# Label-conditioned LoRA projection followed by a length-masked state-space convolution

A Trainium2 kernel in raw Bass, and a series of changes to it. Each change is traced through the code, then its result is given.

The tensor engine first forms the LoRA product that the vector engine adds to the weights, in chunks of 128 rows, and then multiplies groups of four heads by them. Groups 0 to 5 are multiplied directly, and groups 6 and 7 go together through seven combined block products; after that each of the 32 heads is convolved with its own kernel. `act` rounds operands into float32r high parts and copies results out of PSUM, the vector engine forms most of the low parts, the sums and the final `copy_predicated` merge, and the Pool engine and the DMA queues supply the rest. Dependences between engines are waits on counted semaphores, and so are many of those inside an engine's chains.

## The inputs

The reference program's inputs, by name, type and shape:

~~~text
x: float32 [128, 32, 512]
itok_B_0_2: int32 [128]
itok_B_78_3631: int32 [128]
L0_cond_W: float32 [512, 512]
L0_cond_lora_A: float32 [5, 512, 32]
L0_cond_lora_B_w: float32 [512, 32]
L1_cond_log_dt: float32 [32]
L1_cond_C: float32 [32, 64, 2]
L1_cond_log_A_real: float32 [32, 64]
L1_cond_A_imag: float32 [32, 64]
L1_cond_D: float32 [32]
~~~

## The kernel

This version passes the check below. Parts that the changes do not touch are left out, as marked.

~~~python
from contextlib import ExitStack
import math
import concourse.bass as bass
from concourse import mybir
F32 = mybir.dt.float32
F32R = mybir.dt.float32r
BF16 = mybir.dt.bfloat16
I32 = mybir.dt.int32
ALU = mybir.AluOpType
ACT = mybir.ActivationFunctionType
P = 128
H = 32
L = 512
CH = L // P
NLAB = 5
RANK = 32
LOW = (NLAB - 1) * RANK
LORA_SCALING = 0.5
NST = 64
LB = 32
LA = L // LB
HG = P // LA
NG = H // HG
PADK = P + L
GH = 4
GROUPS = H // GH
HALF = L // 2
RAW, TR, XR, LEAD = 4, 5, 4, 3
WARM = 7
ACT_KGEN, DVE_KGEN, PE_KGEN = 3, 3, 5
PAIRS = (6,)
FIRST = PAIRS[0]
ROUND = 1.5 * 2.0 ** 23
LN2_HI = 0.693145751953125
LN2_LO = 1.42860682030941723e-6
def conditioned_residual(nc, xt, idx, wt, a_lab, ab, log_dt, ssm, d_skip, out):
    ctx = ExitStack()
    with ctx:
        def sb(name, shape, dt=F32):
            return ctx.enter_context(nc.sbuf_tensor(name, shape, dt))
        def ps(name, shape):
            return ctx.enter_context(nc.psum_tensor(name, shape, F32))
        def sem(name):
            return ctx.enter_context(nc.semaphore(name))
# ... lines 45 to 60 left out
        with ExitStack() as starting:
            a_raw = starting.enter_context(nc.sbuf_tensor("a_raw", [P, CH, NLAB, RANK], F32))
            a_diff = starting.enter_context(nc.sbuf_tensor("a_diff", [P, CH, LOW], F32))
            ab_raw = starting.enter_context(nc.sbuf_tensor("ab_raw", [P, P + L], F32))
            warm = starting.enter_context(nc.sbuf_tensor("warm", [P, L], BF16))
            idx_i = starting.enter_context(nc.sbuf_tensor("idx_i", [P, 2, P], I32))
# ... lines 67 to 95 left out
        NQ, NP = H * LB, H * LA
        Q_AT, U_AT, V_AT, S_AT = 0, NQ, NQ + NP, NQ + 2 * NP
        zeros = sb("zeros", [H, P])
        with ExitStack() as early:
            phase = early.enter_context(nc.sbuf_tensor("phase", [P, NQ + 2 * NP + 2 * H], F32))
            fac_hi = early.enter_context(nc.sbuf_tensor("fac_hi", [P, NQ + NP], F32R))
            fac_lo = early.enter_context(nc.sbuf_tensor("fac_lo", [P, NQ + NP], F32R))
# ... lines 103 to 106 left out
        with ExitStack() as early:
            whole = early.enter_context(nc.sbuf_tensor("whole", [P, NQ + 2 * NP + 2 * H], F32))
            mag = early.enter_context(nc.sbuf_tensor("mag", [P, NQ + NP], F32))
# ... lines 110 to 112 left out
        k_pad = nc.dram_tensor("k_pad", (H, PADK), F32).ap()
# ... lines 114 to 189 left out
        def f32(ap):
            return ap.bitcast(F32)
        def chunk_order(g):
            return (2, 3, 0, 1) if g == 0 else (0, 1, 2, 3)
        def y_bank(g, d):
            return k_pst[:, d, :] if g == 1 and d < 2 else y_ps[:, d, :]
        def cols(c):
            return slice(c * P, (c + 1) * P)
        def heads_of(g):
            return slice(GH * g, GH * g + GH)
        def buf_of(g):
            return slice(GH * (g % 2), GH * (g % 2) + GH)
        def split_count(g):
            return CH + 2 * g
        def w_parts(c):
            return ((1, slice(0, HALF)), (2, slice(HALF, L))) if c == 0 else ((c + 2, slice(0, L)),)
        LAST = H - 1
# ... lines 207 to 212 left out
        def raw_of(i, name):
            heads = heads_of(PAIRS[i] + (name in ("T3", "X12", "X22", "T2")))
            return x_all[:, heads, fst if name in ("X11", "T1", "X12", "T3") else snd]
        def in_ring(t, at):
            return t[:, at:at + 2, :].rearrange("p s (h c) -> p (s h) c", c=HALF)
# ... lines 218 to 226 left out
        def hi_of(i, name):
            return place[places[i][name]][0]
        def lo_of(i, name):
            return place[places[i][name]][1]
# ... lines 231 to 235 left out
        def hi_at(i, name):
            return 7 * i + op_order.index(name) + 1
        def lo_at(i, name):
            return 7 * i + op_order.index(name) + 1
        def sum_at(i, name):
            return 4 * i + sum_order.index(name) + 1
        def m_at(i, name, banks=2):
            return 14 * i + 2 * m_order.index(name) + banks
        def mix_at(i, name, banks=2):
            return 10 * i + 2 * mix_order.index(name) + banks
        def ring_user(at):
            i = len(PAIRS) - 1
            return m_at(i, next(used_by[name] for name in used_by if places[i][name] == at))
# ... lines 249 to 252 left out
        def _(sp):
            def load_x(g):
                sp.dma_start(x_all[:, heads_of(g), :], xt[:, heads_of(g), :]).then_inc(x_load[g - 1], 16)
            sp.dma_start(ab_raw[0:RANK, :], ab[0:RANK, :]).then_inc(ab_load[0], 16)
            sp.dma_start(ab_raw[RANK:P, :], ab[RANK:P, :]).then_inc(ab_load[1], 16)
            for c in range(1, CH):
                sp.dma_start(w_raw[:, c, :], wt[cols(c), :]).then_inc(w_load[c], 16)
                if c == 1:
                    sp.wait_ge(ab_load[1], 16)
                sp.dma_start(x_all[:, 0:GH, cols(c)], xt[:, 0:GH, cols(c)]).then_inc(x0_load[c], 16)
                if c == 2:
# ... lines 264 to 283 left out
            def load_t(k):
                if k >= RAW:
                    sp.wait_ge(t_lo_done, k - RAW + 1)
                window = bass.AP(k_pad.tensor, k * PADK, [[1, P], [1, L]])
                sp.dma_start(t_raw[:, k % RAW, :], window).then_inc(t_load[k % RAW], 16)
            sp.wait_ge(s_lo_done, 4)
            AHEAD = RAW + TR - 2
# ... lines 291 to 297 left out
            sp.wait_ge(o_done, H)
            sp.dma_start(out[:, LAST, HALF:L], x_all[:, LAST, HALF:L]).then_inc(out_stored, 16)
            sp.wait_ge(o_done, H + 1)
            sp.dma_start(out[:, LAST, 0:HALF], x_all[:, LAST, 0:HALF]).then_inc(out_stored, 16)
            sp.wait_ge(out_stored, 16 * (H + 1))
        @block.gpsimd
        def _(pool):
            own = [0]
            def step(ins):
                own[0] += 1
                ins.then_inc(pool_own, 1)
                pool.wait_ge(pool_own, own[0])
# ... lines 310 to 331 left out
            def ts(o, i, s1, s2, op0, op1):
                step(g.tensor_scalar(o, i, s1, s2, op0, op1))
            def tt(o, a, b, op):
                step(g.tensor_tensor(o, a, b, op))
# ... lines 336 to 362 left out
            T = [tmp[:, i, :] for i in range(12)]
# ... lines 364 to 399 left out
                pool.wait_ge(t_hi_done, k + 1)
                if k >= TR:
                    pool.wait_ge(y2_done, k - TR + 1)
                g.tensor_tensor(t_lo[:, k % TR, :], t_raw[:, k % RAW, ::-1], f32(t_hi[:, k % TR, :]),
                                ALU.subtract).then_inc(t_lo_done, 1)
        @block.scalar
        def _(act):
            s = nc.scalar
            def split_chunk_hi(c):
                act.wait_ge(x0_load[c], 16)
                s.copy(x_hi[:, 0:GH, cols(c)], x_all[:, 0:GH, cols(c)]).then_inc(x_hi_done, 1)
                for n, o in w_parts(c):
                    if n == 1:
                        continue
                    act.wait_ge(w_sum, n)
                    s.copy(w_hi[:, c, o], w_raw[:, c, o]).then_inc(w_hi_done, 1)
            act.dma_start(w_raw[:, 0, :], wt[cols(0), :]).then_inc(w_load[0], 16)
            act.dma_start(x_all[:, 0:GH, cols(0)], xt[:, 0:GH, cols(0)]).then_inc(x0_load[0], 16)
            for c in range(CH):
                split_chunk_hi(c)
            act.wait_ge(a_diffed, 1)
            s.copy(a_hi[:], a_diff[:]).then_inc(a_hi_done, 1)
            act.wait_ge(ab_load[0], 16)
            act.wait_ge(ab_load[1], 16)
            s.mul(b_stack[:], ab_raw[0:3 * RANK, P:P + L], LORA_SCALING).then_inc(b_hi_done, 1)
            def split_x_hi(g, pair):
                act.wait_ge(x_load[g - 1], 16)
                if g >= 2:
                    act.wait_ge(x_used, g - 1)
                b, h = GH * (g % 2) + 2 * pair, GH * g + 2 * pair
                s.copy(x_hi[:, b:b + 2, :], x_all[:, h:h + 2, :]).then_inc(x_hi_done, 1)
            def stack_low(g):
                act.wait_ge(low_read, (NLAB - 1) * (g + 1))
                if g - 2 >= FIRST:
                    act.wait_ge(m_done, m_at((g - 2 - FIRST) // 2, "M4" if g in PAIRS else "M3"))
                elif g >= 2:
                    act.wait_ge(y_done, CH * (g - 1))
                sel = low_sel[:].rearrange("r h b -> r (h b)")
                s.copy(low_stack[0:RANK, g % 2, :], sel).then_inc(lowst_hi, 1)
                s.copy(low_stack[2 * RANK:3 * RANK, g % 2, :], sel).then_inc(lowst_hi2, 1)
            def evict(g, i):
                act.wait_ge(y_done, CH * g + i + 1)
                d = chunk_order(g)[i]
                s.copy(x_all[:, heads_of(g), cols(d)], y_bank(g, d).rearrange("p (h b) -> p h b", b=P))\
                    .then_inc(y_read, 1)
            def split_xs_hi(h):
                if h < GH * FIRST:
                    act.wait_ge(y_read, CH * (h // GH + 1))
                else:
                    i = (h // GH - FIRST) // 2
                    act.wait_ge(alpha_read, 4 * i + 4)
                    act.wait_ge(mixed, mix_at(i, "C21"))
                if h < XR:
                    act.wait_ge(m_done, ring_user("R0" if h < 2 else "R1"))
                else:
                    act.wait_ge(y2_done, h - XR + 1)
                s.copy(xs_hi[:, h % XR, :], x_all[:, h, :]).then_inc(xs_hi_done, 1)
            def split_t_hi(k):
                act.wait_ge(t_load[k % RAW], 16 * (k // RAW + 1))
                if k >= TR:
                    act.wait_ge(y2_done, k - TR + 1)
                s.copy(t_hi[:, k % TR, :], t_raw[:, k % RAW, ::-1]).then_inc(t_hi_done, 1)
            def ahead(h):
                if h + LEAD < H:
                    split_t_hi(h + LEAD)
                    split_xs_hi(h + LEAD)
            def split_op_hi(i, name):
                if name in sum_order:
                    act.wait_ge(x_sum, sum_at(i, name))
                if i > 0:
                    act.wait_ge(m_done, m_at(i - 1, used_by[follows[name]]))
                elif name in sum_order:
                    act.wait_ge(x_used, FIRST - (name in ("T3", "T2")))
                s.copy(hi_of(i, name), raw_of(i, name)).then_inc(op_hi_done, 1)
            def k_functions():
                act.wait_ge(k_args, 1)
                s.activation(half_a[:], half_a[:], ACT.Tanh).then_inc(k_funcs, 1)
                s.activation(mag[:], mag[:], ACT.Exp).then_inc(k_funcs, 1)
                s.activation(phase[:], phase[:], ACT.Sin, scale=2.0 * math.pi).then_inc(k_funcs, 1)
            def k_factors_hi():
                act.wait_ge(k_factors, 1)
                s.copy(fac_hi[:], phase[:, 0:NQ + NP]).then_inc(k_fac_hi, 1)
            def copy_k():
                act.wait_ge(k_product, 1)
                s.copy(k_sb[:], k_ps).then_inc(k_copied, 1)
            for g in range(FIRST):
                if g == 0:
                    split_x_hi(1, 0)
                    split_x_hi(1, 1)
                elif 1 < g < FIRST - 1:
                    split_x_hi(g + 1, 0)
                    split_x_hi(g + 1, 1)
                if g == 2:
                    for n in range(3):
                        act.wait_ge(s_sum, 4)
                        s.copy(s_high[n], s_raw[n]).then_inc(s_hi_done, 1)
                    act.wait_ge(x_load[FIRST - 1], 16)
                    split_op_hi(0, "X11")
                    act.wait_ge(a_summed, 1)
                    s.copy(a_sum_hi[:], a_sum).then_inc(a_sum_hi_done, 1)
                    act.wait_ge(b_diffed, 1)
                    s.mul(b_diff[:], ab_raw[0:3 * RANK, P:P + HALF], LORA_SCALING).then_inc(b_diff_hi_done, 1)
                if g == 3:
                    act.wait_ge(x_load[FIRST], 16)
                    act.wait_ge(a_sum_lo_done, 1)
                    act.wait_ge(b_diff_lo_done, 1)
                    split_op_hi(0, "X22")
                    split_op_hi(0, "X21")
                if g == FIRST - 1:
                    split_op_hi(0, "T3")
                    split_op_hi(0, "T2")
                if g != 1:
                    stack_low(g)
                if g == 0:
                    split_x_hi(2, 0)
                    split_x_hi(2, 1)
                    stack_low(1)
                evict(g, 0)
                evict(g, 1)
                if g == ACT_KGEN:
                    k_functions()
                if g == PE_KGEN:
                    k_factors_hi()
                evict(g, 2)
                if g == FIRST - 1:
                    split_op_hi(0, "T4")
                    split_op_hi(0, "T1")
                evict(g, 3)
            for i, g in enumerate(PAIRS):
                heads_a = heads_of(g)
                if i == 0:
                    s.copy(s_high[3], s_raw[3]).then_inc(s_hi_done, 1)
                copy_k()
                stack_low(g)
                act.wait_ge(op_lo_done, lo_at(i, "T4"))
                for d in range(2):
                    act.wait_ge(m_done, m_at(i, "M1", d + 1))
                    s.copy(x_all[:, heads_a, cols(2 + d)], alpha[d].rearrange("p (h b) -> p h b", b=P))\
                        .then_inc(alpha_read, 1)
                    if d == 0:
                        stack_low(g + 1)
                for h in range(LEAD):
                    split_t_hi(h)
                    if h < 2:
                        split_xs_hi(h)
                act.wait_ge(op_lo_done, lo_at(i, "T1"))
                for d in range(2):
                    act.wait_ge(m_done, m_at(i, "M2", d + 1))
                    s.copy(x_all[:, heads_a, cols(d)], alpha[d].rearrange("p (h b) -> p h b", b=P))\
                        .then_inc(alpha_read, 1)
            for h in range(2, LEAD):
                split_xs_hi(h)
            for h in range(H):
                ahead(h)
        @block.tensor
        def _(pe):
            mm = nc.tensor.matmul
            pe.wait_ge(warm_zero, 1)
            for _ in range(WARM):
                mm(low_ps[:, 0, :], warm[:, 0:P], warm[:], start=True, stop=True)
            pe.wait_ge(consts, 2)
            for c in range(CH):
                mm(fold_ps[c][:, cols(c)], ident[:], ident2[:], start=True, stop=False, skip_group_check=True)
            def fold(out, c, o, start):
                r = slice(RANK * c, RANK * c + RANK)
                mm(out[:, o], ab_raw[r, 0:P], ab_raw[r, P + o.start:P + o.stop], start=start, stop=True,
                   skip_group_check=True).then_inc(folded, 1)
            pe.wait_ge(ab_load[0], 16)
            fold(fold_ps[0], 0, slice(0, HALF), False)
            pe.wait_ge(ab_load[1], 16)
            for c in range(1, CH):
                fold(fold_ps[c], c, slice(0, L), False)
            fold(y_ps[:, CH - 1, :], 0, slice(HALF, L), True)
            def moving(t, g, c):
                return t[:, buf_of(g), cols(c)]
            def by_head(o):
                return o.rearrange("p (h b) -> p h b", b=P)
            def low(g, c):
                o = by_head(low_ps[:, g % 2, :])
                mm(o, a_hi[:, c, :], moving(x_hi, g, c), start=(c == 0), stop=False)
                mm(o, a_lo[:, c, :], moving(x_hi, g, c), start=False, stop=False)
                return mm(o, a_hi[:, c, :], moving(x_lo, g, c), start=False, stop=(c == CH - 1))
            def base(g, d, c):
                o = by_head(y_bank(g, d))
                mm(o, w_hi[:, c, cols(d)], moving(x_hi, g, c), start=(c == 0), stop=False, skip_group_check=True)
                mm(o, w_lo[:, c, cols(d)], moving(x_hi, g, c), start=False, stop=False, skip_group_check=True)
                return mm(o, w_hi[:, c, cols(d)], moving(x_lo, g, c), start=False, stop=False, skip_group_check=True)
            def times_b(g, d):
                pe.wait_ge(lowst_hi2, g + 1)
                pe.wait_ge(lowst_lo, g + 1)
                mm(y_bank(g, d), b_stack[:, cols(d)], low_stack[:, g % 2, :], start=False, stop=True,
                   skip_group_check=True).then_inc(y_done, 1)
            def chunk_hi(c):
                pe.wait_ge(x_hi_done, c + 1)
                for d in range(CH):
                    if c > 0 or d % 2 == 0:
                        pe.wait_ge(w_hi_done, c + 2 if c > 0 else d // 2 + 1)
                    mm(by_head(y_ps[:, d, :]), w_hi[:, c, cols(d)], moving(x_hi, 0, c), start=(c == 0), stop=False,
                       skip_group_check=True)
                pe.wait_ge(x_lo_done, c + 1)
                for d in range(CH):
                    mm(by_head(y_ps[:, d, :]), w_hi[:, c, cols(d)], moving(x_lo, 0, c), start=False, stop=False,
                       skip_group_check=True)
            def chunk_lo(c):
                pe.wait_ge(w_lo_done, c + 1)
                for d in range(CH):
                    last = mm(by_head(y_ps[:, d, :]), w_lo[:, c, cols(d)], moving(x_hi, 0, c), start=False, stop=False,
                              skip_group_check=True)
                return last
            def low_group(g):
                pe.wait_ge(x_hi_done, split_count(g))
                pe.wait_ge(x_lo_done, split_count(g))
                if g >= 2:
                    pe.wait_ge(low_read, (NLAB - 1) * (g - 1))
                for c in range(CH):
                    last = low(g, c)
                last.then_inc(low_done, 1)
            def base_of(g, d):
                if g == 2 and d < 2:
                    pe.wait_ge(y_read, chunk_order(0).index(d) + 1)
                elif g == 1 and d >= 2:
                    pe.wait_ge(y_read, chunk_order(0).index(d) + 1)
                elif g > 1:
                    pe.wait_ge(y_read, CH * (g - 1) + d + 1)
                for c in range(CH):
                    last = base(g, d, c)
                return last
            def k_matmuls():
                pe.wait_ge(k_fac_hi, 1)
                pe.wait_ge(k_fac_lo, 1)
                pe.wait_ge(y_read, CH + 2)
                for n in range(NG):
                    o = k_ps[:, n, :]
                    rows = slice(NQ + n * HG * LA, NQ + (n + 1) * HG * LA)
                    at = slice(n * HG * LB, (n + 1) * HG * LB)
                    mm(o, fac_hi[:, rows], fac_hi[:, at], start=True, stop=False, skip_group_check=True)
                    mm(o, fac_lo[:, rows], fac_hi[:, at], start=False, stop=False, skip_group_check=True)
                    last = mm(o, fac_hi[:, rows], fac_lo[:, at], start=False, stop=True, skip_group_check=True)
                last.then_inc(k_product, 1)
            def blocks(o, h, lag, first, n, ends):
                b, u = h % XR, h % TR
                x = slice((first - lag) * P, (first - lag + n) * P)
                mm(o, t_hi[:, u, cols(lag)], xs_hi[:, b, x], start=(lag == 0), stop=False, skip_group_check=True)
                mm(o, t_lo[:, u, cols(lag)], xs_hi[:, b, x], start=False, stop=False, skip_group_check=True)
                return mm(o, t_hi[:, u, cols(lag)], xs_lo[:, b, x], start=False, stop=ends, skip_group_check=True)
            def wait_head(h):
                pe.wait_ge(xs_hi_done, h + 1)
                pe.wait_ge(xs_lo_done, h + 1)
                pe.wait_ge(t_hi_done, h + 1)
                pe.wait_ge(t_lo_done, h + 1)
                if h >= 2:
                    pe.wait_ge(o_done, h - 1)
            def pass2(h):
                wait_head(h)
                o, b, u = y2_ps[h % 2], h % XR, h % TR
                near, far = cols(0), cols(CH - 1)
                for t, x in ((t_hi, xs_hi), (t_lo, xs_hi), (t_hi, xs_lo)):
                    mm(o, t[:, u, near], x[:, b, :], start=(t is t_hi and x is xs_hi), stop=False, skip_group_check=True)
                    mm(o[:, far], t[:, u, far], x[:, b, near], start=False, stop=False, skip_group_check=True)
                for lag in (1, 2):
                    last = blocks(o[:, lag * P:L], h, lag, lag, CH - lag, lag == 2)
                last.then_inc(y2_done, 1)
            for c in range(CH - 1):
                chunk_hi(c)
                chunk_lo(c)
            chunk_hi(CH - 1)
            pe.wait_ge(a_hi_done, 1)
            pe.wait_ge(a_lo_done, 1)
            pe.wait_ge(x_hi_done, CH)
            pe.wait_ge(x_lo_done, CH)
            pe.wait_ge(w_sum, CH + 1)
            for c in range(CH):
                last = low(0, c)
            last.then_inc(low_done, 1)
            chunk_lo(CH - 1).then_inc(x_used, 1)
            low_group(1)
            base_of(1, 0)
            base_of(1, 1)
            pe.wait_ge(b_hi_done, 1)
            pe.wait_ge(b_lo_done, 1)
            for d in chunk_order(0):
                times_b(0, d)
            base_of(1, 2)
            base_of(1, 3).then_inc(x_used, 1)
            for d in range(CH):
                times_b(1, d)
            for g in range(2, FIRST):
                low_group(g)
                base_of(g, 0)
# ... lines 689 to 692 left out
                times_b(g, 2)
                base_of(g, 3).then_inc(x_used, 1)
                times_b(g, 3)
            def three(o, wh, wl, x, xl, start, stop):
                mm(o, wh, x, start=start, stop=False, skip_group_check=True)
                mm(o, wl, x, start=False, stop=False, skip_group_check=True)
                return mm(o, wh, xl, start=False, stop=stop, skip_group_check=True)
            def low_of(g, first, stop, wh, wl, i, name):
                o = by_head(low_ps[:, g % 2, :])
                for c in range(2):
                    last = three(o, wh[:, c, :], wl[:, c, :], hi_of(i, name)[:, :, cols(c)],
                                 lo_of(i, name)[:, :, cols(c)], first and c == 0, stop and c == 1)
                return last
            def product(o, d, wh, wl, i, name, start):
                for c in range(2):
                    last = three(by_head(o[d]), wh[:, c, cols(d)], wl[:, c, cols(d)], hi_of(i, name)[:, :, cols(c)],
                                 lo_of(i, name)[:, :, cols(c)], start and c == 0, False)
                return last
            def plus_b(o, d, b, g):
                return mm(o[d], b, low_stack[:, g % 2, :], start=False, stop=True, skip_group_check=True)
            def wait_op(i, name):
                pe.wait_ge(op_hi_done, hi_at(i, name))
                pe.wait_ge(op_lo_done, lo_at(i, name))
            def wait_low(g):
                pe.wait_ge(lowst_hi2, g + 1)
                pe.wait_ge(lowst_lo, g + 1)
# ... lines 719 to 721 left out
            def pair(i):
                g = PAIRS[i]
                wait_op(i, "X21")
                pe.wait_ge(low_read, (NLAB - 1) * (g - 1))
                low_of(g, True, False, a_hi[:, 0:2, :], a_lo[:, 0:2, :], i, "X11")
                low_of(g, False, True, a_hi[:, 2:4, :], a_lo[:, 2:4, :], i, "X21").then_inc(low_done, 1)
                wait_op(i, "X22")
                if i == 0:
                    pe.wait_ge(a_sum_hi_done, 1)
                    pe.wait_ge(a_sum_lo_done, 1)
                pe.wait_ge(low_read, (NLAB - 1) * g)
                low_of(g + 1, True, False, a_sum_hi[:], a_sum_lo[:], i, "X22")
                wait_op(i, "T3")
                low_of(g + 1, False, True, a_hi[:, 0:2, :], a_lo[:, 0:2, :], i, "T3").then_inc(low_done, 1)
                k_matmuls()
                wait_op(i, "T2")
                pe.wait_ge(s_hi_done, 3)
                pe.wait_ge(s_lo_done, 3)
                for d in range(2):
                    if i > 0:
                        pe.wait_ge(mixed, mix_at(i - 1, "C21", d + 1))
                    else:
                        pe.wait_ge(y_read, CH * (FIRST - 1) + d + 1)
                    product(beta, d, s_high[1], s_low[1], i, "T2", True).then_inc(m_done, 1)
                pe.wait_ge(k_copied, 1)
                for d in range(2):
                    product(alpha, d, w11_hi, w11_lo, i, "X11", True).then_inc(m_done, 1)
                wait_op(i, "T1")
                for d in range(2):
                    if i > 0:
                        pe.wait_ge(mixed, mix_at(i - 1, "C12", d + 1))
                    else:
                        pe.wait_ge(y_read, CH * (FIRST - 1) + d + 3)
                    product(gamma, d, s_high[0], s_low[0], i, "T1", True)
                    if d == 0:
                        wait_low(g + 1)
                    plus_b(gamma, d, b_stack[:, cols(2 + d)], g + 1).then_inc(m_done, 1)
                for d in range(2):
                    pe.wait_ge(mixed, mix_at(i, "U2", d + 1))
                    product(beta, d, s_high[2], s_low[2], i, "T3", False).then_inc(m_done, 1)
                for d in range(2):
                    pe.wait_ge(alpha_read, 4 * i + d + 1)
                    product(alpha, d, w12_hi, w12_lo, i, "X21", False)
                    plus_b(alpha, d, b_stack[:, cols(d)], g).then_inc(m_done, 1)
                if i == 0:
                    pe.wait_ge(s_hi_done, 4)
                    pe.wait_ge(s_lo_done, 4)
                    pe.wait_ge(b_diff_hi_done, 1)
                    pe.wait_ge(b_diff_lo_done, 1)
                for d in range(2):
                    pe.wait_ge(mixed, mix_at(i, "C22", d + 1))
                    product(gamma, d, s_high[3], s_low[3], i, "X22", False)
                    plus_b(gamma, d, b_diff[:, cols(d)], g + 1).then_inc(m_done, 1)
                for d in range(2):
                    pe.wait_ge(mixed, mix_at(i, "U3", d + 1))
                    product(beta, d, w22_hi, w22_lo, i, "T4", False)
                    plus_b(beta, d, b_stack[:, cols(2 + d)], g).then_inc(m_done, 1)
            for i in range(len(PAIRS)):
                pair(i)
            for h in range(LAST):
                if h < 2:
                    pe.wait_ge(alpha_read, 4 * len(PAIRS) - 1 + h)
                pass2(h)
            wait_head(LAST)
# ... lines 786 to 790 left out
            for lag in range(2):
                last = blocks(y2_ps[0][:, lag * P:HALF], LAST, lag, lag, 2 - lag, lag == 1)
            last.then_inc(y2_done, 1)
        @block.vector
        def _(dve):
            v = nc.vector
            own = [0]
            def step(ins):
                own[0] += 1
                ins.then_inc(dve_own, 1)
                dve.wait_ge(dve_own, own[0])
            def split_chunk(c):
                dve.wait_ge(folded, c + 1)
                dve.wait_ge(w_load[c], 16)
                for n, o in w_parts(c):
                    if n == 2:
                        dve.wait_ge(folded, CH + 1)
                    out = y_ps[:, CH - 1, :] if n == 2 else fold_ps[c]
                    v.scalar_tensor_tensor(w_raw[:, c, o], out[:, o], LORA_SCALING, w_raw[:, c, o],
                                           ALU.mult, ALU.add).then_inc(w_sum, 1)
                    if n == 1:
                        dve.wait_ge(w_sum, 1)
                        v.tensor_copy(w_hi[:, c, o], w_raw[:, c, o]).then_inc(w_hi_done, 1)
                        dve.wait_ge(w_hi_done, 1)
                dve.wait_ge(x_hi_done, c + 1)
                v.tensor_tensor(x_lo[:, 0:GH, cols(c)], x_all[:, 0:GH, cols(c)],
                                f32(x_hi[:, 0:GH, cols(c)]), ALU.subtract).then_inc(x_lo_done, 1)
                dve.wait_ge(w_hi_done, c + 2)
                v.tensor_tensor(w_lo[:, c, :], w_raw[:, c, :], f32(w_hi[:, c, :]), ALU.subtract)\
                    .then_inc(w_lo_done, 1)
            v.memset(warm[:], 0.0).then_inc(warm_zero, 1)
            mid, lo = slice(RANK, 2 * RANK), slice(2 * RANK, 3 * RANK)
            for c in range(CH):
                split_chunk(c)
                if c == 2:
                    dve.wait_ge(a_load, 16)
# ... lines 827 to 831 left out
            dve.wait_ge(b_hi_done, 1)
            v.scalar_tensor_tensor(b_stack[lo, :], ab_raw[lo, P:P + L], LORA_SCALING, f32(b_stack[lo, :]),
                                   ALU.mult, ALU.subtract).then_inc(b_lo_done, 1)
            dve.wait_ge(a_lo_done, 1)
            v.tensor_tensor(a_sum, a_diff[:, 0:2, :], a_diff[:, 2:4, :], ALU.add).then_inc(a_summed, 1)
            dve.wait_ge(b_lo_done, 1)
            v.tensor_tensor(ab_raw[0:3 * RANK, P:P + HALF], ab_raw[0:3 * RANK, P:P + HALF],
                            ab_raw[0:3 * RANK, P + HALF:P + L], ALU.subtract).then_inc(b_diffed, 1)
            dve.wait_ge(idx_load, 16)
            dve.wait_ge(consts, 5)
# ... lines 842 to 847 left out
            def split_x_lo(g, pair):
                dve.wait_ge(x_hi_done, split_count(g - 1) + pair + 1)
                b, h = GH * (g % 2) + 2 * pair, GH * g + 2 * pair
                v.tensor_tensor(x_lo[:, b:b + 2, :], x_all[:, h:h + 2, :], f32(x_hi[:, b:b + 2, :]),
                                ALU.subtract).then_inc(x_lo_done, 1)
# ... lines 853 to 868 left out
            def split_xs_lo(h):
                dve.wait_ge(xs_hi_done, h + 1)
                v.tensor_tensor(xs_lo[:, h % XR, :], x_all[:, h, :], f32(xs_hi[:, h % XR, :]),
                                ALU.subtract).then_inc(xs_lo_done, 1)
            def ts(o, i, s1, s2, op0, op1):
                step(v.tensor_scalar(o, i, s1, s2, op0, op1))
            def tt(o, a, b, op):
                step(v.tensor_tensor(o, a, b, op))
            def outer(o, col, ramp, n):
                tt(o.rearrange("p (h n) -> p h n", n=n), col.unsqueeze(2).to_broadcast([P, H, n]),
                   ramp.unsqueeze(1).to_broadcast([P, H, n]), ALU.mult)
            def k_phases():
                dve.wait_ge(k_base, 1)
                outer(phase[:, Q_AT:U_AT], turns[:], ramp_b[:], LB)
                outer(phase[:, U_AT:V_AT], turns[:], ramp_a[:], LA)
                ts(phase[:, V_AT:S_AT], phase[:, U_AT:V_AT], shift[:, 1:2], 1.0, ALU.add, ALU.mult)
                ts(phase[:, Q_AT:V_AT], phase[:, Q_AT:V_AT], shift[:, 0:1], 1.0, ALU.add, ALU.mult)
                ts(phase[:, S_AT:S_AT + H], turns[:], 0.5, 0.0, ALU.mult, ALU.add)
                ts(phase[:, S_AT + H:], turns[:], 1.0, 0.0, ALU.mult, ALU.add)
            def k_wraps():
                ts(whole[:], phase[:], 1.0, ROUND, ALU.mult, ALU.add)
                ts(whole[:], whole[:], 1.0, -ROUND, ALU.mult, ALU.add)
                tt(phase[:], phase[:], whole[:], ALU.subtract)
                outer(mag[:, 0:NQ], re_dta[:], ramp_b[:], LB)
                own[0] += 1
                v.tensor_tensor(mag[:, NQ:NQ + NP].rearrange("p (h n) -> p h n", n=LA),
                                re_dta[:].unsqueeze(2).to_broadcast([P, H, LA]),
                                ramp_a[:].unsqueeze(1).to_broadcast([P, H, LA]), ALU.mult).then_inc(dve_own, 1)
                dve.wait_ge(dve_own, own[0])
                v.nop().then_inc(k_args, 1)
            def k_reciprocal():
                dve.wait_ge(k_den, 1)
                v.reciprocal(recip[:], tmp[:, 2, :]).then_inc(k_recip, 1)
            def k_scale():
                dve.wait_ge(k_gains, 1)
                q, cu, cv = phase[:, Q_AT:U_AT], phase[:, U_AT:V_AT], phase[:, V_AT:S_AT]
                def by_head(o, col):
                    o = o.rearrange("p (h n) -> p h n", n=LA)
                    tt(o, o, col.unsqueeze(2).to_broadcast([P, H, LA]), ALU.mult)
                tt(q, q, mag[:, 0:NQ], ALU.mult)
                tt(cu, cu, mag[:, NQ:NQ + NP], ALU.mult)
                tt(cv, cv, mag[:, NQ:NQ + NP], ALU.mult)
                by_head(cu, tmp[:, 9, :])
                by_head(cv, tmp[:, 10, :])
                v.tensor_tensor(cu, cu, cv, ALU.add).then_inc(k_factors, 1)
            mask = len_mask[:].rearrange("p d b -> p (d b)")
            def merge(h):
                if h + LEAD < H:
                    split_xs_lo(h + LEAD)
                dve.wait_ge(y2_done, h + 1)
                v.copy_predicated(x_all[:, h, :], mask, y2_ps[h % 2]).then_inc(o_done, 1)
            def split_op_lo(i, name):
                dve.wait_ge(op_hi_done, hi_at(i, name))
                v.tensor_tensor(lo_of(i, name), raw_of(i, name), f32(hi_of(i, name)), ALU.subtract)\
                    .then_inc(op_lo_done, 1)
            def k_factors_lo():
                dve.wait_ge(k_fac_hi, 1)
                v.tensor_tensor(fac_lo[:], phase[:, 0:NQ + NP], f32(fac_hi[:]), ALU.subtract).then_inc(k_fac_lo, 1)
            def length_mask():
                for d in range(CH):
                    step(v.tensor_scalar(len_mask[:, d, :], len_f, l_iota[:, d:d + 1], None, ALU.is_gt))
            def sum_w():
                dve.wait_ge(w_hi_done, CH + 1)
                dve.wait_ge(w_lo_done, CH)
                v.tensor_tensor(w22, w21, w22, ALU.add).then_inc(s_sum, 1)
                dve.wait_ge(s_sum, 1)
                v.tensor_tensor(w21, w21, w11, ALU.subtract).then_inc(s_sum, 1)
                dve.wait_ge(s_sum, 2)
                v.tensor_tensor(w11, w22, w11, ALU.subtract).then_inc(s_sum, 1)
                dve.wait_ge(s_sum, 3)
                v.tensor_tensor(w12, w12, w11, ALU.subtract).then_inc(s_sum, 1)
            def split_s_lo(n):
                dve.wait_ge(s_hi_done, n + 1)
                v.tensor_tensor(s_low[n], s_raw[n], f32(s_high[n]), ALU.subtract).then_inc(s_lo_done, 1)
            def sum_x(i, name):
                x11, x12, x21, x22 = [raw_of(i, part) for part in ("X11", "X12", "X21", "X22")]
                o, p, q, split = {"T1": (x11, x12, x11, "X11"), "T3": (x12, x12, x22, "X11"),
                                  "T2": (x22, x22, x11, "X22"), "T4": (x21, x21, x22, "X21")}[name]
                dve.wait_ge(op_lo_done, lo_at(i, split))
                if name != "T1":
                    dve.wait_ge(x_sum, sum_at(i, name) - 1)
                v.tensor_tensor(o, p, q, ALU.subtract).then_inc(x_sum, 1)
            for g in range(FIRST):
                if g == 0:
                    split_x_lo(1, 0)
                    split_x_lo(1, 1)
                select_low(g)
                if g == 1:
                    split_x_lo(2, 1)
                elif 1 < g < FIRST - 1:
                    split_x_lo(g + 1, 0)
                    split_x_lo(g + 1, 1)
# ... lines 961 to 963 left out
                if g == 2:
                    dve.wait_ge(a_sum_hi_done, 1)
                    v.tensor_tensor(a_sum_lo[:], a_sum, f32(a_sum_hi[:]), ALU.subtract).then_inc(a_sum_lo_done, 1)
                    dve.wait_ge(b_diff_hi_done, 1)
                    v.scalar_tensor_tensor(b_diff[lo, :], ab_raw[lo, P:P + HALF], LORA_SCALING, f32(b_diff[lo, :]),
                                           ALU.mult, ALU.subtract).then_inc(b_diff_lo_done, 1)
                    k_wraps()
                if g == DVE_KGEN:
                    for name in ("X11", "X22", "X21"):
                        split_op_lo(0, name)
                    for n in range(3):
                        split_s_lo(n)
                    k_reciprocal()
                if g == DVE_KGEN + 1:
                    for name in sum_order:
                        sum_x(0, name)
                if g == FIRST - 1:
                    k_scale()
                    split_op_lo(0, "T3")
                    split_op_lo(0, "T2")
                    k_factors_lo()
            for i, g in enumerate(PAIRS):
                a, b = heads_of(g), heads_of(g + 1)
                def mix(d, o, p, bank, m):
                    dve.wait_ge(m_done, m_at(i, m, d + 1))
                    v.tensor_tensor(o, p, bank[d].rearrange("p (h b) -> p h b", b=P), ALU.add).then_inc(mixed, 1)
                split_op_lo(i, "T4")
                split_op_lo(i, "T1")
                select_low(g)
                select_low(g + 1)
                if i == 0:
                    split_s_lo(3)
                for d in range(2):
                    dve.wait_ge(alpha_read, 4 * i + d + 1)
                    mix(d, x_all[:, b, cols(d)], x_all[:, a, cols(2 + d)], beta, "M6")
                for d in range(2):
                    mix(d, x_all[:, b, cols(2 + d)], x_all[:, a, cols(2 + d)], beta, "M7")
                if i == 0:
                    length_mask()
                for d in range(2):
                    dve.wait_ge(mixed, mix_at(i, "U3", d + 1))
                    u3 = x_all[:, b, cols(2 + d)]
                    mix(d, u3, u3, gamma, "M5")
                for h in range(2):
                    split_xs_lo(h)
                for d in range(2):
                    u2 = x_all[:, b, cols(d)]
                    mix(d, u2, u2, gamma, "M3")
                for d in range(2):
                    m1 = x_all[:, a, cols(2 + d)]
                    mix(d, m1, m1, beta, "M4")
            for h in range(2, LEAD):
                split_xs_lo(h)
            for h in range(LAST):
                merge(h)
            for n, c in enumerate((slice(HALF, L), slice(0, HALF))):
                dve.wait_ge(y2_done, H + n)
                v.copy_predicated(x_all[:, LAST, c], mask[:, c], y2_ps[1 - n][:, c]).then_inc(o_done, 1)
def kernel(x, itok_B_0_2, itok_B_78_3631, L0_cond_W, L0_cond_lora_A, L0_cond_lora_B_w,
# ... lines 1023 to 1026 left out
    C = np.asarray(L1_cond_C)
    ssm = np.stack([np.asarray(L1_cond_log_A_real).T, np.asarray(L1_cond_A_imag).T,
                    C[:, :, 0].T, C[:, :, 1].T], axis=1)
    A = np.asarray(L0_cond_lora_A)
    arrays = {
# ... lines 1032 to 1035 left out
        "ab": np.concatenate([A[0].reshape(CH, P, RANK).transpose(0, 2, 1).reshape(CH * RANK, P),
                              np.tile(np.asarray(L0_cond_lora_B_w).T, (CH, 1))], axis=1),
# ... lines 1038 to 1043 left out
    args = [nc.dram_tensor(k, v.shape, mybir.dt.from_np(v.dtype), kind="ExternalInput").ap()
            for k, v in arrays.items()]
    out = nc.dram_tensor("out_0", (P, H, L), F32, kind="ExternalOutput").ap()
# ... lines 1047 to 1050 left out
~~~

## The check

Each version is built for the chip and then run in the instruction-level simulator with its race detector on. The run must end, and the outputs must be finite and agree with the reference within bounds. A version can fail by a data race (a PSUM bank conflict among them), a semaphore race, a deadlock, NaN or inf, wrong values, a read of memory that it has not written, or a refusal by the build. The simulator fills memory that was never written with NaN and refuses most reads of bytes that still belong to an earlier tile.

## Change 1, to the kernel above

~~~diff
--- before.py
+++ after.py
@@ -409,8 +409,6 @@
                 act.wait_ge(x0_load[c], 16)
                 s.copy(x_hi[:, 0:GH, cols(c)], x_all[:, 0:GH, cols(c)]).then_inc(x_hi_done, 1)
                 for n, o in w_parts(c):
-                    if n == 1:
-                        continue
                     act.wait_ge(w_sum, n)
                     s.copy(w_hi[:, c, o], w_raw[:, c, o]).then_inc(w_hi_done, 1)
             act.dma_start(w_raw[:, 0, :], wt[cols(0), :]).then_inc(w_load[0], 16)
@@ -495,21 +493,21 @@
                         s.copy(s_high[n], s_raw[n]).then_inc(s_hi_done, 1)
                     act.wait_ge(x_load[FIRST - 1], 16)
                     split_op_hi(0, "X11")
+                    split_op_hi(0, "X21")
                     act.wait_ge(a_summed, 1)
                     s.copy(a_sum_hi[:], a_sum).then_inc(a_sum_hi_done, 1)
                     act.wait_ge(b_diffed, 1)
                     s.mul(b_diff[:], ab_raw[0:3 * RANK, P:P + HALF], LORA_SCALING).then_inc(b_diff_hi_done, 1)
-                if g == 3:
-                    act.wait_ge(x_load[FIRST], 16)
-                    act.wait_ge(a_sum_lo_done, 1)
-                    act.wait_ge(b_diff_lo_done, 1)
-                    split_op_hi(0, "X22")
-                    split_op_hi(0, "X21")
                 if g == FIRST - 1:
                     split_op_hi(0, "T3")
                     split_op_hi(0, "T2")
                 if g != 1:
                     stack_low(g)
+                if g == 2:
+                    act.wait_ge(x_load[FIRST], 16)
+                    act.wait_ge(a_sum_lo_done, 1)
+                    act.wait_ge(b_diff_lo_done, 1)
+                    split_op_hi(0, "X22")
                 if g == 0:
                     split_x_hi(2, 0)
                     split_x_hi(2, 1)
@@ -521,9 +519,8 @@
                 if g == PE_KGEN:
                     k_factors_hi()
                 evict(g, 2)
-                if g == FIRST - 1:
-                    split_op_hi(0, "T4")
-                    split_op_hi(0, "T1")
+                if g == PE_KGEN:
+                    copy_k()
                 evict(g, 3)
             for i, g in enumerate(PAIRS):
                 heads_a = heads_of(g)
@@ -560,16 +557,14 @@
             pe.wait_ge(consts, 2)
             for c in range(CH):
                 mm(fold_ps[c][:, cols(c)], ident[:], ident2[:], start=True, stop=False, skip_group_check=True)
-            def fold(out, c, o, start):
+            for c in range(CH):
+                if c < 2:
+                    pe.wait_ge(ab_load[c], 16)
                 r = slice(RANK * c, RANK * c + RANK)
-                mm(out[:, o], ab_raw[r, 0:P], ab_raw[r, P + o.start:P + o.stop], start=start, stop=True,
+                mm(fold_ps[c], ab_raw[r, 0:P], ab_raw[r, P:P + L], start=False, stop=True,
                    skip_group_check=True).then_inc(folded, 1)
-            pe.wait_ge(ab_load[0], 16)
-            fold(fold_ps[0], 0, slice(0, HALF), False)
-            pe.wait_ge(ab_load[1], 16)
-            for c in range(1, CH):
-                fold(fold_ps[c], c, slice(0, L), False)
-            fold(y_ps[:, CH - 1, :], 0, slice(HALF, L), True)
+            for _ in range(2):
+                mm(y_ps[:, CH - 1, :], warm[:, 0:P], warm[:], start=True, stop=True)
             def moving(t, g, c):
                 return t[:, buf_of(g), cols(c)]
             def by_head(o):
@@ -589,7 +584,7 @@
                 pe.wait_ge(lowst_lo, g + 1)
                 mm(y_bank(g, d), b_stack[:, cols(d)], low_stack[:, g % 2, :], start=False, stop=True,
                    skip_group_check=True).then_inc(y_done, 1)
-            def chunk_hi(c):
+            def chunk(c):
                 pe.wait_ge(x_hi_done, c + 1)
                 for d in range(CH):
                     if c > 0 or d % 2 == 0:
@@ -600,7 +595,6 @@
                 for d in range(CH):
                     mm(by_head(y_ps[:, d, :]), w_hi[:, c, cols(d)], moving(x_lo, 0, c), start=False, stop=False,
                        skip_group_check=True)
-            def chunk_lo(c):
                 pe.wait_ge(w_lo_done, c + 1)
                 for d in range(CH):
                     last = mm(by_head(y_ps[:, d, :]), w_lo[:, c, cols(d)], moving(x_hi, 0, c), start=False, stop=False,
@@ -659,10 +653,9 @@
                 for lag in (1, 2):
                     last = blocks(o[:, lag * P:L], h, lag, lag, CH - lag, lag == 2)
                 last.then_inc(y2_done, 1)
-            for c in range(CH - 1):
-                chunk_hi(c)
-                chunk_lo(c)
-            chunk_hi(CH - 1)
+            chunk(0)
+            chunk(1)
+            chunk(2)
             pe.wait_ge(a_hi_done, 1)
             pe.wait_ge(a_lo_done, 1)
             pe.wait_ge(x_hi_done, CH)
@@ -671,7 +664,7 @@
             for c in range(CH):
                 last = low(0, c)
             last.then_inc(low_done, 1)
-            chunk_lo(CH - 1).then_inc(x_used, 1)
+            chunk(3).then_inc(x_used, 1)
             low_group(1)
             base_of(1, 0)
             base_of(1, 1)
@@ -802,16 +795,9 @@
             def split_chunk(c):
                 dve.wait_ge(folded, c + 1)
                 dve.wait_ge(w_load[c], 16)
-                for n, o in w_parts(c):
-                    if n == 2:
-                        dve.wait_ge(folded, CH + 1)
-                    out = y_ps[:, CH - 1, :] if n == 2 else fold_ps[c]
-                    v.scalar_tensor_tensor(w_raw[:, c, o], out[:, o], LORA_SCALING, w_raw[:, c, o],
+                for _, o in w_parts(c):
+                    v.scalar_tensor_tensor(w_raw[:, c, o], fold_ps[c][:, o], LORA_SCALING, w_raw[:, c, o],
                                            ALU.mult, ALU.add).then_inc(w_sum, 1)
-                    if n == 1:
-                        dve.wait_ge(w_sum, 1)
-                        v.tensor_copy(w_hi[:, c, o], w_raw[:, c, o]).then_inc(w_hi_done, 1)
-                        dve.wait_ge(w_hi_done, 1)
                 dve.wait_ge(x_hi_done, c + 1)
                 v.tensor_tensor(x_lo[:, 0:GH, cols(c)], x_all[:, 0:GH, cols(c)],
                                 f32(x_hi[:, 0:GH, cols(c)]), ALU.subtract).then_inc(x_lo_done, 1)
@@ -982,6 +968,7 @@
                     split_op_lo(0, "T3")
                     split_op_lo(0, "T2")
                     k_factors_lo()
+                    length_mask()
             for i, g in enumerate(PAIRS):
                 a, b = heads_of(g), heads_of(g + 1)
                 def mix(d, o, p, bank, m):
@@ -998,8 +985,6 @@
                     mix(d, x_all[:, b, cols(d)], x_all[:, a, cols(2 + d)], beta, "M6")
                 for d in range(2):
                     mix(d, x_all[:, b, cols(2 + d)], x_all[:, a, cols(2 + d)], beta, "M7")
-                if i == 0:
-                    length_mask()
                 for d in range(2):
                     dve.wait_ge(mixed, mix_at(i, "U3", d + 1))
                     u3 = x_all[:, b, cols(2 + d)]
~~~

The change moves the `w_hi` copy of chunk 0's first half to `act`, folds whole chunks, merges the chunk matmuls, moves `length_mask`, and rearranges the `split_op_hi` and `copy_k` calls. Two things are to be checked: whether the `op_hi_done` counts from `hi_at` match the order in which `X21` and `X22` are copied, and whether `T4` and `T1` are copied before `split_op_lo` waits for them.

`act` now copies `X11`, `X21` and `X22` in group 2, raising `op_hi_done` to 3. The vector engine splits them in group 3, behind `split_x_lo(4, 1)`, which waits for `x_hi_done` at 12. That increment belongs to `split_x_hi(4, 1)`, queued on `act` behind all three, and ScalarE's queue is strict FIFO (the Trainium skill, "TensorE: Matmul & The Clock Gate"). The swapped order does no harm there.

Both calls for `T4` and `T1` are deleted and none is added. Seven names take counts 1 to 7, but `op_hi_done` stops at 5, so the vector engine's splits of these two would wait forever.

Something else comes first. `copy_k()` is added under `g == PE_KGEN`, and the call in the pair loop stays, so `k_sb` is written twice. Both writes wait only for `k_product` at 1. Between them `evict(5, 3)` waits for `y_done`, raised before `k_matmuls`, and the `s_high[3]` copy waits for nothing. No wait orders the second write after the first. `act` reaches it before its own wait on `op_lo_done`, so the race precedes the standstill.

Verdict: it fails with a data race.

Result: the version failed with a data race.

~~~text
RaceCondition: Single-core race (core 0)
WRITE(k_sb) without proper synchronization with prior op WRITE(k_sb) which is Activation instruction #73, but this WRITE is only synchronized with Activation instructions through #71.
Prior Instruction I-618 : ACT TensorCopy wait:S[k_product]>=1 out=[dt.float32@k_sb_set:[[1024, 128], [1, 1024]]] in=[dt.float32@k_ps_set:[[1024, 128], [1, 1024]]]  update:S[k_copied]++1
Current Instruction I-623 : ACT TensorCopy wait:S[k_product]>=1 out=[dt.float32@k_sb_set:[[1024, 128], [1, 1024]]] in=[dt.float32@k_ps_set:[[1024, 128], [1, 1024]]]  update:S[k_copied]++1
~~~

## Change 2, to the kernel above

This one passes the check and is taken as given; a later change starts from it.

~~~diff
--- before.py
+++ after.py
@@ -409,8 +409,6 @@
                 act.wait_ge(x0_load[c], 16)
                 s.copy(x_hi[:, 0:GH, cols(c)], x_all[:, 0:GH, cols(c)]).then_inc(x_hi_done, 1)
                 for n, o in w_parts(c):
-                    if n == 1:
-                        continue
                     act.wait_ge(w_sum, n)
                     s.copy(w_hi[:, c, o], w_raw[:, c, o]).then_inc(w_hi_done, 1)
             act.dma_start(w_raw[:, 0, :], wt[cols(0), :]).then_inc(w_load[0], 16)
@@ -560,16 +558,14 @@
             pe.wait_ge(consts, 2)
             for c in range(CH):
                 mm(fold_ps[c][:, cols(c)], ident[:], ident2[:], start=True, stop=False, skip_group_check=True)
-            def fold(out, c, o, start):
+            for c in range(CH):
+                if c < 2:
+                    pe.wait_ge(ab_load[c], 16)
                 r = slice(RANK * c, RANK * c + RANK)
-                mm(out[:, o], ab_raw[r, 0:P], ab_raw[r, P + o.start:P + o.stop], start=start, stop=True,
+                mm(fold_ps[c], ab_raw[r, 0:P], ab_raw[r, P:P + L], start=False, stop=True,
                    skip_group_check=True).then_inc(folded, 1)
-            pe.wait_ge(ab_load[0], 16)
-            fold(fold_ps[0], 0, slice(0, HALF), False)
-            pe.wait_ge(ab_load[1], 16)
-            for c in range(1, CH):
-                fold(fold_ps[c], c, slice(0, L), False)
-            fold(y_ps[:, CH - 1, :], 0, slice(HALF, L), True)
+            for _ in range(2):
+                mm(y_ps[:, CH - 1, :], warm[:, 0:P], warm[:], start=True, stop=True)
             def moving(t, g, c):
                 return t[:, buf_of(g), cols(c)]
             def by_head(o):
@@ -589,7 +585,7 @@
                 pe.wait_ge(lowst_lo, g + 1)
                 mm(y_bank(g, d), b_stack[:, cols(d)], low_stack[:, g % 2, :], start=False, stop=True,
                    skip_group_check=True).then_inc(y_done, 1)
-            def chunk_hi(c):
+            def chunk(c):
                 pe.wait_ge(x_hi_done, c + 1)
                 for d in range(CH):
                     if c > 0 or d % 2 == 0:
@@ -600,7 +596,6 @@
                 for d in range(CH):
                     mm(by_head(y_ps[:, d, :]), w_hi[:, c, cols(d)], moving(x_lo, 0, c), start=False, stop=False,
                        skip_group_check=True)
-            def chunk_lo(c):
                 pe.wait_ge(w_lo_done, c + 1)
                 for d in range(CH):
                     last = mm(by_head(y_ps[:, d, :]), w_lo[:, c, cols(d)], moving(x_hi, 0, c), start=False, stop=False,
@@ -659,10 +654,9 @@
                 for lag in (1, 2):
                     last = blocks(o[:, lag * P:L], h, lag, lag, CH - lag, lag == 2)
                 last.then_inc(y2_done, 1)
-            for c in range(CH - 1):
-                chunk_hi(c)
-                chunk_lo(c)
-            chunk_hi(CH - 1)
+            chunk(0)
+            chunk(1)
+            chunk(2)
             pe.wait_ge(a_hi_done, 1)
             pe.wait_ge(a_lo_done, 1)
             pe.wait_ge(x_hi_done, CH)
@@ -671,7 +665,7 @@
             for c in range(CH):
                 last = low(0, c)
             last.then_inc(low_done, 1)
-            chunk_lo(CH - 1).then_inc(x_used, 1)
+            chunk(3).then_inc(x_used, 1)
             low_group(1)
             base_of(1, 0)
             base_of(1, 1)
@@ -802,16 +796,9 @@
             def split_chunk(c):
                 dve.wait_ge(folded, c + 1)
                 dve.wait_ge(w_load[c], 16)
-                for n, o in w_parts(c):
-                    if n == 2:
-                        dve.wait_ge(folded, CH + 1)
-                    out = y_ps[:, CH - 1, :] if n == 2 else fold_ps[c]
-                    v.scalar_tensor_tensor(w_raw[:, c, o], out[:, o], LORA_SCALING, w_raw[:, c, o],
+                for _, o in w_parts(c):
+                    v.scalar_tensor_tensor(w_raw[:, c, o], fold_ps[c][:, o], LORA_SCALING, w_raw[:, c, o],
                                            ALU.mult, ALU.add).then_inc(w_sum, 1)
-                    if n == 1:
-                        dve.wait_ge(w_sum, 1)
-                        v.tensor_copy(w_hi[:, c, o], w_raw[:, c, o]).then_inc(w_hi_done, 1)
-                        dve.wait_ge(w_hi_done, 1)
                 dve.wait_ge(x_hi_done, c + 1)
                 v.tensor_tensor(x_lo[:, 0:GH, cols(c)], x_all[:, 0:GH, cols(c)],
                                 f32(x_hi[:, 0:GH, cols(c)]), ALU.subtract).then_inc(x_lo_done, 1)
@@ -982,6 +969,7 @@
                     split_op_lo(0, "T3")
                     split_op_lo(0, "T2")
                     k_factors_lo()
+                    length_mask()
             for i, g in enumerate(PAIRS):
                 a, b = heads_of(g), heads_of(g + 1)
                 def mix(d, o, p, bank, m):
@@ -998,8 +986,6 @@
                     mix(d, x_all[:, b, cols(d)], x_all[:, a, cols(2 + d)], beta, "M6")
                 for d in range(2):
                     mix(d, x_all[:, b, cols(2 + d)], x_all[:, a, cols(2 + d)], beta, "M7")
-                if i == 0:
-                    length_mask()
                 for d in range(2):
                     dve.wait_ge(mixed, mix_at(i, "U3", d + 1))
                     u3 = x_all[:, b, cols(2 + d)]
~~~

## Change 3, to the kernel above

~~~diff
--- before.py
+++ after.py
@@ -998,8 +998,6 @@
                     mix(d, x_all[:, b, cols(d)], x_all[:, a, cols(2 + d)], beta, "M6")
                 for d in range(2):
                     mix(d, x_all[:, b, cols(2 + d)], x_all[:, a, cols(2 + d)], beta, "M7")
-                if i == 0:
-                    length_mask()
                 for d in range(2):
                     dve.wait_ge(mixed, mix_at(i, "U3", d + 1))
                     u3 = x_all[:, b, cols(2 + d)]
~~~

The change removes the call to `length_mask` between the `M7` and `M5` mixes on the vector engine. Two things are to be checked: whether `len_mask` is written before `copy_predicated` reads it through `mask`, and whether the `M5` mixes remain ordered after the values they read by `mixed` and `m_done` alone.

`length_mask` writes `len_mask` in four `tensor_scalar` steps, one for each `d` in `range(CH)`. The deleted lines hold its call; the definition remains and is now unused. The reader is `mask`, a rearranged view of `len_mask`. `merge(h)` passes it to `v.copy_predicated(x_all[:, h, :], mask, y2_ps[h % 2])` for heads 0 to 30, and two more calls use it for the last head. The waits in front of `merge(0)` concern `xs_hi_done` and `y2_done`; they bring data for `xs_hi` and `y2_ps`, not a mask.

The `M6` mixes raise `mixed` twice and the `M7` mixes twice more. Each `M5` mix waits for `mix_at(i, "U3", d + 1)` and then for its own `m_done` count. The removed steps counted only on `dve_own`, where `step` raises and waits for the same number, so the mixes keep their order.

The mask does not survive. At `merge(0)` the bytes under `len_mask` hold no mask written for it, and the check refuses the read. On the chip the predicate would be arbitrary.

Verdict: it reads memory that it has not written, or goes out of bounds.

Result: the version read memory that it had not written, or went out of bounds.

~~~text
RuntimeError: Attempt to read data for sbuf tensor len_mask (id: 66) accessed memory that's potentially conflicting with
  - mag (line 109, 
~~~

## Change 4, on top of change 2

~~~diff
--- before.py
+++ after.py
@@ -519,32 +519,45 @@
                 if g == PE_KGEN:
                     k_factors_hi()
                 evict(g, 2)
-                if g == FIRST - 1:
-                    split_op_hi(0, "T4")
-                    split_op_hi(0, "T1")
+                if g == PE_KGEN:
+                    copy_k()
                 evict(g, 3)
             for i, g in enumerate(PAIRS):
                 heads_a = heads_of(g)
+                split_op_hi(i, "T4")
+                split_op_hi(i, "T1")
                 if i == 0:
                     s.copy(s_high[3], s_raw[3]).then_inc(s_hi_done, 1)
-                copy_k()
+                if g == PE_KGEN + 1 and i > 0:
+                    copy_k()
                 stack_low(g)
                 act.wait_ge(op_lo_done, lo_at(i, "T4"))
                 for d in range(2):
                     act.wait_ge(m_done, m_at(i, "M1", d + 1))
                     s.copy(x_all[:, heads_a, cols(2 + d)], alpha[d].rearrange("p (h b) -> p h b", b=P))\
                         .then_inc(alpha_read, 1)
-                    if d == 0:
-                        stack_low(g + 1)
-                for h in range(LEAD):
-                    split_t_hi(h)
-                    if h < 2:
-                        split_xs_hi(h)
+                stack_low(g + 1)
+                if i + 1 < len(PAIRS):
+                    act.wait_ge(x_load[g + 1], 16)
+                    act.wait_ge(x_load[g + 2], 16)
+                    for name in ("X11", "X22", "X21"):
+                        split_op_hi(i + 1, name)
+                if g == PE_KGEN - 1:
+                    k_factors_hi()
+                if i + 1 < len(PAIRS):
+                    split_op_hi(i + 1, "T3")
+                if i + 1 == len(PAIRS):
+                    for h in range(LEAD):
+                        split_t_hi(h)
+                        if h < 2:
+                            split_xs_hi(h)
                 act.wait_ge(op_lo_done, lo_at(i, "T1"))
                 for d in range(2):
                     act.wait_ge(m_done, m_at(i, "M2", d + 1))
                     s.copy(x_all[:, heads_a, cols(d)], alpha[d].rearrange("p (h b) -> p h b", b=P))\
                         .then_inc(alpha_read, 1)
+                if i + 1 < len(PAIRS):
+                    split_op_hi(i + 1, "T2")
             for h in range(2, LEAD):
                 split_xs_hi(h)
             for h in range(H):
~~~

The change moves the `T4` and `T1` copies into the pair loop, puts `copy_k` before the last `evict` of group `PE_KGEN`, and runs `stack_low(g + 1)` after both `alpha` copies. Two things are to be checked: whether `k_product` can be reached without that last `evict`, and whether both `M1` products can finish before `wait_low(g + 1)` is satisfied.

`k_product` is raised at the end of `k_matmuls` in `pair(0)`. The tensor engine's group loop ends with `times_b(5, 3)`, whose `y_done` of 24 is what `evict(5, 3)` waits for, so that loop cannot need the evict. In `pair(0)` the `X` parts date from groups 2 and 3, `low_read` at 24 was already awaited by `stack_low(5)`, and `T3` is copied ahead of `stack_low(5)`. `k_factors_hi` stands before `evict(5, 2)`, and `k_factors_lo` waits only for it. `k_product` is reached without the evict.

MATMULs complete in program order (the Trainium skill, "TensorE: Matmul & The Clock Gate"). The `beta` products need `y_read` at 21 and 22, then `k_copied` at 1; both `alpha` products follow and raise `m_done`. Only later come `wait_op(i, "T1")` and `wait_low(g + 1)`. Before its `alpha` copies `act` needs `low_read` at 28, whose product precedes `k_matmuls`, and the low part of `T4`, fed by the copy at the loop's head. So both `M1` results arrive before `stack_low(7)` is needed.

`PAIRS` has one entry: `i > 0` is false, `copy_k` runs once, and `T4` and `T1` are copied once each.

Verdict: it passes the check.

Result: the version passed the check.
